# A change to a kernel

A Trainium2 kernel in raw Bass. Each change is traced through the code before it is run; then its result is given, and at the end why.

## The inputs

From the reference program:

~~~python
kernel_name = 'mk_seq_postln_d1_jaxref_r4_1a40e1'
_drawn_inputs = setup_inputs
def setup_inputs(seed: int=0):
    np.random.seed(seed)
    _w = jnp.asarray
    def _L0_attn_setup():
        import jax, jax.numpy as jnp
        import numpy as np
        import math
        B, N, E, D = (4, 2048, 256, 64)
        key = jax.random.key(seed)
        kx, kq, kk, kv, ko = jax.random.split(key, 5)
        x = jax.random.normal(kx, (B, N, E), dtype=jnp.float32)
        wq = jnp.sign(jax.random.normal(kq, (D, E), dtype=jnp.float32)) / math.sqrt(E)
        wk = jnp.sign(jax.random.normal(kk, (D, E), dtype=jnp.float32)) / math.sqrt(E)
        wv = jnp.sign(jax.random.normal(kv, (D, E), dtype=jnp.float32)) / math.sqrt(E)
        wo = jnp.sign(jax.random.normal(ko, (E, D), dtype=jnp.float32)) / math.sqrt(D)
        return {'x': x, 'wq': wq, 'wk': wk, 'wv': wv, 'wo': wo}
    _L0_attn_in = _L0_attn_setup()
    def _L0_ffn_setup():
        import jax, jax.numpy as jnp
        import numpy as np
        D_IN, D_HID = (256, 1024)
        def _ternary(key, shape):
            return jax.random.randint(key, shape, -1, 2).astype(jnp.float32)
        def _tlin(x, w, s):
            return jnp.einsum('bsi,oi->bso', x, w) * s
        key = jax.random.key(seed)
        ks = jax.random.split(key, 12)
        inv = lambda fan: 1.0 / np.sqrt(fan).astype(np.float32)
        return {'x': jax.random.normal(ks[0], (4, 512, D_IN), dtype=jnp.float32), 'w1_w': _ternary(ks[1], (D_HID, D_IN)), 'w1_s': jax.random.uniform(ks[2], (D_HID,), dtype=jnp.float32) * inv(D_IN), 'w2_w': _ternary(ks[3], (D_HID, D_IN)), 'w2_s': jax.random.uniform(ks[4], (D_HID,), dtype=jnp.float32) * inv(D_IN), 'h1_w': _ternary(ks[5], (D_HID, D_HID)), 'h1_s': jax.random.uniform(ks[6], (D_HID,), dtype=jnp.float32) * inv(D_HID), 'h2_w': _ternary(ks[7], (D_HID, D_HID)), 'h2_s': jax.random.uniform(ks[8], (D_HID,), dtype=jnp.float32) * inv(D_HID), 'w3_w': _ternary(ks[9], (D_IN, D_HID)), 'w3_s': jax.random.uniform(ks[10], (D_IN,), dtype=jnp.float32) * inv(D_HID)}
    _L0_ffn_in = _L0_ffn_setup()
    _d = {'L0_attn_x': _L0_attn_in['x'], 'L0_attn_wq': _L0_attn_in['wq'], 'L0_attn_wk': _L0_attn_in['wk'], 'L0_attn_wv': _L0_attn_in['wv'], 'L0_attn_wo': _L0_attn_in['wo'], 'L0_ffn_w1_w': _L0_ffn_in['w1_w'], 'L0_ffn_w1_s': _L0_ffn_in['w1_s'], 'L0_ffn_w2_w': _L0_ffn_in['w2_w'], 'L0_ffn_w2_s': _L0_ffn_in['w2_s'], 'L0_ffn_h1_w': _L0_ffn_in['h1_w'], 'L0_ffn_h1_s': _L0_ffn_in['h1_s'], 'L0_ffn_h2_w': _L0_ffn_in['h2_w'], 'L0_ffn_h2_s': _L0_ffn_in['h2_s'], 'L0_ffn_w3_w': _L0_ffn_in['w3_w'], 'L0_ffn_w3_s': _L0_ffn_in['w3_s']}
    _x0 = _d['L0_attn_x']
    _d['L0_attn_x'] = jax.random.normal(jax.random.fold_in(jax.random.key(seed), 1), (1, 4096, 256), dtype=_x0.dtype)
    del _x0
    return _d
def setup_inputs(seed=0):
    import zlib
    import numpy as np
    out = dict(_drawn_inputs(seed))
    spreads = {}
    factors = {'L0_ffn_w1_w': 8.0,
     'L0_ffn_w1_s': 8.0,
     'L0_ffn_w2_w': 8.0,
     'L0_ffn_w2_s': 8.0,
     'L0_ffn_h1_w': 8.0,
     'L0_ffn_h1_s': 8.0,
     'L0_ffn_h2_w': 8.0,
     'L0_ffn_h2_s': 8.0,
     'L0_ffn_w3_w': 8.0,
     'L0_ffn_w3_s': 8.0}
    for name, (base, spread) in spreads.items():
        noise = np.random.default_rng([zlib.crc32(name.encode()), seed]).standard_normal(out[name].shape)
        drawn = base * np.exp(spread * noise) if base else spread * noise
        out[name] = jnp.asarray(drawn.astype(out[name].dtype))
    for name, factor in factors.items():
        out[name] = (out[name] * factor).astype(out[name].dtype)
    return out
~~~

## The kernel

This version passes the check below. Parts that the changes do not touch are left out, as marked.

~~~python
import math
import concourse.bass as bass
from concourse import mybir
from contextlib import ExitStack
P = 128
TOK, E, D, HID = 4096, 256, 64, 1024
BLK = 512
NB = TOK // BLK
NP = NB // 2
TPB = BLK // P
EC = E // P
HC = HID // P
HALF = HID // 2
KH = HC // 2
EPS = 1e-5
CTX_SCALE = math.sqrt(3.0 / D)
NCST = 4
WCH = 1024
W1_AT, W2_AT = 0, EC * HID
FRONT = [*range(2, NB), 0, 1]
NPROD = 7
USES = 18
# ... lines 23 to 31 stand in the diff
WARM_START, WARM_TR, WARM_L1 = 7, 3, 4
TR1_AFTER = 5
def quarters(p):
    return (0, 1, 2, 3, 4, 5) if p % 2 == 0 else (1, 0, 3, 2, 5, 4)
def homes(p, l):
    a, b, c, d, e, f = quarters(p)
    return (a, b, c, d, e, f) if l == 0 else (f, e, b, a, c, d)
def slot_of(p, u):
    return (u - 2 if p == NP - 1 and u >= 16 else u) % SLOTS
def operand_home(p, u):
    if u < 2 * NPROD:
        x11, x21, x12, x22, t2, _ = homes(p, u // NPROD)
        return (x11, x21, t2, x11, x21, x12, x22)[u % NPROD]
    x11, x21, _, _, t2, c11 = homes(p, 1)
    return (c11, t2, x11, x21)[u - 2 * NPROD]
def build(nc, xT_in, xr_in, wkv_src, wq_in, wo_in, w1_in, w2_in, h1_in, h2_in, w3_src, sc_in, s3_in, out):
    f32, f32r, i32, u16 = mybir.dt.float32, mybir.dt.float32r, mybir.dt.int32, mybir.dt.uint16
    ALU, ACT, AX = mybir.AluOpType, mybir.ActivationFunctionType, mybir.AxisListType
    ctx = ExitStack()
    with ctx:
        def sem(name):
            return ctx.enter_context(nc.semaphore(name))
# ... lines 54 to 56 left out
        def sb(name, shape, dt=f32):
            at = top[0]
            top[0] = at + -(-math.prod(shape[1:]) * width[dt] // 32) * 32
            assert top[0] <= nc.sbuf_usable_end
            return nc.alloc_sbuf_tensor_at(name, shape, dt, offset=at)
        def over(name, at, shape, dt=f32):
            return nc.alloc_sbuf_tensor_at(name, shape, dt, offset=at)
        w12 = sb("w12", [P, 2 * EC * HID], f32r)
        w3_at = top[0]
        w3 = sb("w3", [P, HC, E], f32r)
        ring = sb("ring", [P, SLOTS, KH, HALF], f32r)
        q_at = top[0]
        quarter = [sb(f"quarter{i}", [P, KH, BLK]) for i in range(6)]
        u_at = top[0]
        U = sb("U", [P, 2, KH, BLK])
# ... lines 72 to 80 left out
        junk = sb("junk", [P, 2 * WCH], mybir.dt.uint8)
# ... lines 82 to 84 left out
        sc = sb("sc", [P, 4, HC])
# ... lines 86 to 93 left out
        lowf = sb("lowf", [P, 4, BITS])
# ... lines 95 to 105 left out
        unit = [over(f"unit{i}", unit_at[i], [P, 4, HALF]) for i in range(NU)]
        beside = [over(f"beside{i}", beside_at[i], [P, HALF]) for i in range(NU)]
        scaled = U[:, 1, 2:4, :].rearrange("p a n -> p (a n)").rearrange("p (t e) -> p t e", e=E)
        ps = ctx.enter_context(nc.psum_tensor("ps", [P, 8, BLK], f32))
        A, B = 0, 4
        w12_dram = nc.dram_tensor("w12_dram", (P, 2 * EC * HID), f32, kind="Internal").ap()
        w3_dram = nc.dram_tensor("w3_dram", (P, HC * E), f32, kind="Internal").ap()
        combos = nc.dram_tensor("combos", (P, 2, NPROD, KH, HALF), f32, kind="Internal").ap()
        combo_of = (5, 6, 0, 4, 3, 1, 2)
        wkv_in, cst_in, x_first = sem("wkv_in"), sem("cst_in"), sem("x_first")
        xf_in = [sem(f"xf_in{i}") for i in range(4)]
        w12_relayed = [sem(f"w12_relayed{i}") for i in range(2)]
        w12_in = [sem(f"w12_in{i}") for i in range(2)]
        w3_relayed, w3_in = sem("w3_relayed"), sem("w3_in")
        unit_in = [sem(f"unit_in{i}") for i in range(NU)]
        unit_out = [sem(f"unit_out{i}") for i in range(NU)]
        hidden_relayed = [sem(f"hidden_relayed{l}") for l in range(2)]
        ring_in = [sem(f"ring_in{k}") for k in range(SLOTS)]
        zeros_made, made = sem("zeros_made"), sem("made")
        combo_step, combos_made, bits_done = sem("combo_step"), sem("combos_made"), sem("bits_done")
        flagsum, fsum_done, flag_done = sem("flagsum"), sem("fsum_done"), sem("flag_done")
        kv_ready, kv_out = sem("kv_ready"), sem("kv_out")
        et_ready, et_out = sem("et_ready"), sem("et_out")
        t1_ready, t1_out, t1_split = sem("t1_ready"), sem("t1_out"), sem("t1_split")
        q_ready, qhi_done, qlo_done = sem("q_ready"), sem("qhi_done"), sem("qlo_done")
# ... lines 131 to 137 stand in the diff
        stats_done = [sem(f"stats_done{i}") for i in range(2)]
        aggr_done = [sem(f"aggr_done{i}") for i in range(2)]
        ve_done = [sem(f"ve_done{i}") for i in range(2)]
        rstd_done = [sem(f"rstd_done{i}") for i in range(2)]
        norm_done = [sem(f"norm_done{i}") for i in range(2)]
        tile_scaled = sem("tile_scaled")
        tile_sum = [sem(f"tile_sum{i}") for i in range(2)]
        tile_stats = [sem(f"tile_stats{i}") for i in range(2)]
        tile_aggr = [sem(f"tile_aggr{i}") for i in range(2)]
        tile_ve = [sem(f"tile_ve{i}") for i in range(2)]
        tile_rstd = [sem(f"tile_rstd{i}") for i in range(2)]
        tile_norm = [sem(f"tile_norm{i}") for i in range(2)]
        stored = [sem(f"stored{i}") for i in range(2)]
        def n_prod(L, n, j):
# ... lines 152 to 159 stand in the diff
            return {2: 2 * c + 1, 3: 8 + c, 4: 12 + c, 5: 2 * c}[n]
        def n_copy(L, i, j):
            return 12 * L + 4 * i + j + 1
        def n_add(L, i, j):
            return 12 * L + 4 * i + j + 1
        def n_gelu(L, i, j):
            return 16 * L + 4 * i + j + 1
        def xf_T(b):
            return 16 * (2 if b < 2 else 3 + 2 * ((b - 2) // 4) + (b - 2) // 2 % 2)
        def xf_rows(b):
            return 48 if b < 2 else xf_T(b) + 16
        UNIT_STORED = 32
        def rows_bank(b):
            if b < NB - 2:
                return A + 2 * (b % 2)
            return B + 2 * (b % 2)
# ... lines 176 to 180 left out
        def low_halves(ap):
            return ap.bitcast(u16).rearrange("p (n two) -> p n two", two=2)[:, :, 0]
# ... lines 183 to 187 left out
        def _(sp):
# ... lines 189 to 196 left out
            def load_w12(i):
                at = i * EC * HID
                sp.wait_ge(w12_relayed[i], 16)
                sp.dma_start(w12[:, at:at + EC * HID].bitcast(f32), w12_dram[:, at:at + EC * HID]).then_inc(w12_in[i], 16)
            def relay_hidden(l):
                src = sources[l].rearrange("p (h i n) -> p h i n", h=2, i=KH)[:, :, :, 0:HALF]
                for h in range(2):
                    sp.dma_start(combos[:, l, 5 + h, :, :], src[:, h, :, :]).then_inc(hidden_relayed[l], 16)
            def load_unit(i):
                if i >= 6:
                    sp.wait_ge(l1_tile, 2 * HC * (i - 5))
                src = sources[i // KH].rearrange("p (h i n) -> p h i n", h=2, i=KH)[:, :, i % KH, :]
                sp.dma_start(unit[i][:, :, :].rearrange("p (h a) n -> p h (a n)", h=2), src).then_inc(unit_in[i], 16)
            def store_unit(i):
                sp.wait_ge(combos_made, i + 1)
                sp.dma_start(combos[:, i // KH, 0:4, i % KH, :], unit[i][:, :, :]).then_inc(unit_out[i], 16)
                sp.dma_start(combos[:, i // KH, 4, i % KH, :], beside[i][:, :]).then_inc(unit_out[i], 16)
            def load_ring(g):
                L, n = g // NPROD, g % NPROD
                if g >= SLOTS:
                    sp.wait_ge(prod, n_prod((g - SLOTS) // NPROD, (g - SLOTS) % NPROD, KH - 1))
# ... lines 218 to 223 left out
            def store_block(b):
                sp.wait_ge(norm_done[1], b + 1)
# ... lines 226 to 232 left out
            for dst, src in ((wo[:, :], wo_in), (wq[:, :, :], wq_in), (sc[:, :, :], sc_in), (s3b[:, :], s3_in.partition_broadcast(P))):
                sp.dma_start(dst, src).then_inc(cst_in, 16)
# ... lines 235 to 246 left out
            sp.wait_ge(kv_ready, 5)
            load_rows(0)
            load_unit(2)
            load_w12(0)
            sp.wait_ge(kv_ready, 6)
            load_rows(1)
            load_w12(1)
            load_unit(3)
            store_unit(0)
            store_unit(1)
            load_unit(4)
            relay_hidden(0)
            load_unit(5)
            store_unit(2)
            load_ring(0)
            load_ring(1)
# ... lines 263 to 269 stand in the diff
            load_x(3, 3)
            sp.dma_start(w3_dram, w3_src).then_inc(w3_relayed, 16)
            for p in range(NP):
                g = 2 * NPROD * p
                load_ring(g + 3)
                if p > 0:
                    store_block(2 * p - 2)
                load_ring(g + 4)
                if p > 0:
                    store_block(2 * p - 1)
# ... lines 280 to 285 stand in the diff
                    load_x(2 * p + 3, (2 * p + 3) % 4)
                if p == 0:
                    store_unit(5)
                load_ring(g + 6)
                if p == 0:
                    store_unit(6)
                if p < NP - 1:
                    for b in (2 * p + 2, 2 * p + 3):
                        sp.wait_ge(q_ready, b + 1)
                        load_rows(b)
                for n in range(7, 14 if p == NP - 1 else 17):
                    if p == 0 and n == 8:
                        store_unit(7)
                    load_ring(g + n)
                    if p == 0 and n == 9:
                        sp.wait_ge(w3_relayed, 16)
                        sp.wait_ge(unit_out[5], UNIT_STORED)
                        sp.wait_ge(bits_done, n_bits("sums", 5))
                        sp.dma_start(w3[:, :, :].rearrange("p k e -> p (k e)").bitcast(f32), w3_dram).then_inc(w3_in, 16)
# ... lines 305 to 312 left out
        def _(pool):
# ... lines 314 to 320 left out
            nc.gpsimd.memset(lowf[:, :, :], 0.0).then_inc(made, 1)
            pool.wait_ge(made, 6)
            def combine(i):
                w11, w21, w12_, w22 = (unit[i][:, a, :] for a in range(4))
                pool.wait_ge(unit_in[i], 16)
                pool.wait_ge(bits_done, n_bits("whole", i))
                if i in (4, 5):
                    pool.wait_ge(op_ready, 2)
                if i >= 6:
                    pool.wait_ge(h_made, 2 * HC)
                nc.gpsimd.tensor_tensor(beside[i][:, :], w11, w21, ALU.subtract).then_inc(combo_step, 1)
                pool.wait_ge(combo_step, 3 * i + 1)
                nc.gpsimd.tensor_tensor(w21, w21, w22, ALU.add).then_inc(combo_step, 1)
                pool.wait_ge(combo_step, 3 * i + 2)
                nc.gpsimd.tensor_tensor(w11, w21, w11, ALU.subtract).then_inc(combo_step, 1)
                pool.wait_ge(combo_step, 3 * i + 3)
                nc.gpsimd.tensor_tensor(w12_, w12_, w11, ALU.subtract).then_inc(combos_made, 1)
            def inverse_deviation(ln, n):
                k = (n - ln) % 2
                pool.wait_ge(aggr_done[ln], n)
                nc.gpsimd.tensor_tensor(ve[ln][:, k, :], mv[ln][:, k, :, 1], eps[:, :], ALU.add).then_inc(ve_done[ln], 1)
                pool.wait_ge(ve_done[ln], n)
                nc.gpsimd.tensor_tensor(rstd[ln][:, k, :], ve[ln][:, k, :], nhalf[:, :], ALU.pow).then_inc(rstd_done[ln], 1)
# ... lines 344 to 349 left out
            def quarter_made(p, l, which, c):
                if l == 0:
                    pool.wait_ge(h_made, HC * (2 * p + which // 2) + KH * (which % 2) + c + 1)
                else:
                    pool.wait_ge(gelu_done, n_gelu(2 * p, (0, 1, 3, 2)[which], c))
            def differences(p, l):
                L = 2 * p + l
                x11, _, x12, x22, t2 = (quarter[i] for i in homes(p, l)[:5])
                for c in range(KH):
                    quarter_made(p, l, 0, c)
                    quarter_made(p, l, 2, c)
                    nc.gpsimd.tensor_tensor(x12[:, c, :], x12[:, c, :], x11[:, c, :], ALU.subtract).then_inc(t_done, 1)
                    quarter_made(p, l, 3, c)
                    pool.wait_ge(t_done, n_t(L, 2 * c))
                    if l == 1:
                        pool.wait_ge(lo_done, n_split(p, 5, c))
                    elif p > 0:
                        pool.wait_ge(lo_done, n_split(p - 1, 16, c))
                    else:
                        pool.wait_ge(unit_out[0], UNIT_STORED)
                        pool.wait_ge(bits_done, n_bits("sums", 0))
                    nc.gpsimd.tensor_tensor(t2[:, c, :], x22[:, c, :], x12[:, c, :], ALU.subtract).then_inc(t_done, 1)
            def further_differences(p, l):
                L, u0 = 2 * p + l, NPROD * l
                x11, x21, _, _, t2 = (quarter[i] for i in homes(p, l)[:5])
                for c in range(KH):
                    pool.wait_ge(lo_done, n_split(p, u0, c))
                    pool.wait_ge(t_done, n_t(L, 2 * c + 1))
                    nc.gpsimd.tensor_tensor(x11[:, c, :], t2[:, c, :], x11[:, c, :], ALU.subtract).then_inc(t_done, 1)
                for c in range(KH):
                    pool.wait_ge(lo_done, n_split(p, u0 + 1, c))
                    nc.gpsimd.tensor_tensor(x21[:, c, :], x21[:, c, :], t2[:, c, :], ALU.subtract).then_inc(t_done, 1)
# ... lines 382 to 398 stand in the diff
                    inverse_deviation(0, 2 * p + 2)
                    inverse_deviation(0, 2 * p + 3)
                further_differences(p, 1)
                inverse_deviation(1, 2 * p + 1)
            inverse_deviation_tilewise(1)
        @block.scalar
        def _(act):
            taken = [0]
            def bits(src, s, col):
# ... lines 408 to 423 stand in the diff
                bits(low_halves(w3[:, h * KH:(h + 1) * KH, :].rearrange("p k e -> p (k e)")), 3, h)
            def hi_of_q(b, bank):
                act.wait_ge(q_ready, b + 1)
                if b >= 2:
                    act.wait_ge(op_ready, b - 1)
                if b in (2, 3):
                    act.wait_ge(unit_out[b + 2], UNIT_STORED)
                    act.wait_ge(bits_done, n_bits("sums", b + 2))
                nc.scalar.copy(qs[b % 2][:, :], ps[:, bank, :]).then_inc(qhi_done, 1)
            def hi_of_transposed(b, bank):
                act.wait_ge(tr_ready, b + 1)
                if b in (2, 3):
                    act.wait_ge(unit_out[b + 4], UNIT_STORED)
                for c in range(EC):
                    nc.scalar.copy(x1T[b % 2][:, 0, c, :], ps[:, bank + c, :]).then_inc(trhi_done, 1)
            def silu(beta, j, base):
                act.wait_ge(l1_tile, 2 * HC * beta + 2 * j + 1)
                if beta > 0 or j >= 2:
                    act.wait_ge(h_made, HC * beta + j - 1)
# ... lines 443 to 446 left out
            def slot_free(p, u):
# ... lines 448 to 455 left out
                elif u < 2 * NPROD:
                    act.wait_ge(prod, n_prod(2 * p + u // NPROD, u % NPROD, KH - 1))
                elif u < 16:
                    act.wait_ge(w3a, p + 1)
                elif u == 16:
# ... lines 461 to 463 left out
            def hi(p, u, c):
                L, n = 2 * p + u // NPROD, u % NPROD
                if u >= 2 * NPROD:
                    act.wait_ge(gelu_done, n_gelu(2 * p + 1, u - 2 * NPROD, c))
                elif n in (2, 3, 4, 5):
                    act.wait_ge(t_done, n_t(L, t_of(n, c)))
                elif u < NPROD:
                    beta, at = {0: (2 * p, 0), 1: (2 * p, KH), 6: (2 * p + 1, KH)}[n]
                    act.wait_ge(h_made, HC * beta + at + c + 1)
                else:
                    act.wait_ge(gelu_done, n_gelu(2 * p, {0: 0, 1: 1, 6: 2}[n], c))
                slot_free(p, u)
                nc.scalar.copy(R[slot_of(p, u)][:, 0, c, :], quarter[operand_home(p, u)][:, c, :]).then_inc(hi_done, 1)
            def copy_out(L, i, j):
                act.wait_ge(prod, n_prod(L, (0, 2, 3)[i], j))
                if i == 1:
                    act.wait_ge(gelu_done, n_gelu(L, 0, j))
                elif L > 0:
                    act.wait_ge(gelu_done, n_gelu(L - 1, 3 if i == 0 else 2, j))
                if i == 0 and L == 0:
                    act.wait_ge(unit_out[3], UNIT_STORED)
                if i == 2 and L == 0:
                    act.wait_ge(unit_out[4], UNIT_STORED)
                if i == 2 and L % 2 == 0 and L > 0:
                    act.wait_ge(sum_done[1], L)
                nc.scalar.copy(U[:, 1 if i == 2 else 0, j, :], ps[:, B + j, :]).then_inc(cp_done, 1)
            def gelu(p, l, i, j):
                L, u0 = 2 * p + l, NPROD * l
                x11, x21, x12, x22, t2, c11 = homes(p, l)
                chunk = j if i in (0, 3) else KH + j
                if i == 0:
                    act.wait_ge(add_done, n_add(L, 0, j))
                    src, dst = U[:, 0, j, :], c11
                    if l == 1:
                        act.wait_ge(lo_done, n_split(p, 6, j))
                    elif p > 0:
                        act.wait_ge(lo_done, n_split(p - 1, 17, j))
                    else:
                        for i in range(KH):
                            act.wait_ge(unit_out[i], UNIT_STORED)
                elif i == 1:
                    act.wait_ge(prod, n_prod(L, 4, j))
                    src, dst = ps[:, B + j, :], t2
                    act.wait_ge(lo_done, n_split(p, u0 + 2, j))
                    act.wait_ge(t_done, n_t(L, 15))
                elif i == 2:
                    act.wait_ge(add_done, n_add(L, 1, j))
                    src, dst = U[:, 1, j, :], x11
                    act.wait_ge(lo_done, n_split(p, u0 + 3, j))
                else:
                    act.wait_ge(add_done, n_add(L, 2, j))
                    src, dst = U[:, 0, j, :], x21
                    act.wait_ge(lo_done, n_split(p, u0 + 4, j))
                nc.scalar.activation(quarter[dst][:, j, :], src, ACT.Gelu, scale=sc[:, 2 + l, chunk:chunk + 1]).then_inc(gelu_done, 1)
            def hidden(p, l):
                L, u0 = 2 * p + l, NPROD * l
                more = p < NP - 1
                for j in range(KH):
                    copy_out(L, 0, j)
                    hi(p, u0 + 2, j)
                if L == 0:
                    bits_of_whole(5)
# ... lines 526 to 541 stand in the diff
                        if l == 0:
                            hi_of_q(2 * p + 2 + i, A + i)
                        else:
                            hi_of_transposed(2 * p + 2 + i, A + 2 * i)
# ... lines 546 to 560 stand in the diff
                    for c in range(KH):
                        hi(p, u0 + 9, c)
                for j in range(KH):
                    gelu(p, l, 3, j)
                    if l == 0:
                        hi(p, u0 + 8, j)
                    elif not more:
                        hi(p, u0 + 10, j)
# ... lines 569 to 576 stand in the diff
            for i in range(4):
                bits_of_w12(i)
            act.wait_ge(cst_in, 16 * NCST)
            hi_of_transposed(0, 6)
            for j in range(HC):
                silu(0, j, A)
                if j == 0:
# ... lines 584 to 601 stand in the diff
                if p < NP - 1:
                    beta = 2 * p + 2
                    for j in range(HC):
                        silu(beta, j, B)
                        hi(p, 15 + j // KH, j % KH)
                    for j in range(HC):
                        silu(beta + 1, j, B)
                        if j < KH:
                            hi(p, 17, j)
                        else:
                            hi(p + 1, 0, j - KH)
                    for c in range(KH):
                        hi(p + 1, 1, c)
        @block.vector
        def _(dve):
            def flag_out(s):
# ... lines 618 to 646 left out
            def stats(ln, b, n):
                y = xr[:, b % 4, :].rearrange("p (t e) -> p t e", e=E)
                dve.wait_ge(sum_done[ln], n)
                if n > 2:
                    dve.wait_ge(norm_done[ln], n - 2)
                elif b == 2:
# ... lines 653 to 657 left out
                for q in range(TPB):
                    last = nc.vector.bn_aggr(mv[ln][:, b % 2, q, :], st[ln][:, b % 2, q, :])
                last.then_inc(aggr_done[ln], 1)
            def normalise(ln, b, n):
                y = xr[:, b % 4, :].rearrange("p (t e) -> p t e", e=E)
                dve.wait_ge(rstd_done[ln], n)
                for q in range(TPB):
                    last = nc.vector.tensor_scalar(y[:, q, :], y[:, q, :], mv[ln][:, b % 2, q, 0:1], rstd[ln][:, b % 2, q:q + 1],
                                                   ALU.subtract, ALU.mult)
                last.then_inc(norm_done[ln], 1)
            def gate(p, beta, j, base):
                x11, x21, x12, x22 = homes(p, 0)[:4]
                dst = ((x11, x21), (x12, x22))[beta % 2][j // KH]
                dve.wait_ge(silu_done, HC * beta + j + 1)
                dve.wait_ge(l1_tile, 2 * HC * beta + 2 * j + 2)
                nc.vector.scalar_tensor_tensor(quarter[dst][:, j % KH, :], ps[:, base + (2 * j + 1) % 4, :], sc[:, 1, j:j + 1],
# ... lines 674 to 686 stand in the diff
                dve.wait_ge(cp_done, n_copy(L, 0, j))
                dve.wait_ge(prod, n_prod(L, 1, j))
                nc.vector.tensor_tensor(U[:, 0, j, :], ps[:, A + j, :], U[:, 0, j, :], ALU.add).then_inc(add_done, 1)
            def add_fourth(L, j):
                dve.wait_ge(cp_done, n_copy(L, 2, j))
                dve.wait_ge(prod, n_prod(L, 5, j))
                nc.vector.tensor_tensor(U[:, 1, j, :], ps[:, A + j, :], U[:, 1, j, :], ALU.add).then_inc(add_done, 1)
            def add_third(L, j):
                dve.wait_ge(cp_done, n_copy(L, 1, j))
                dve.wait_ge(prod, n_prod(L, 6, j))
                nc.vector.tensor_tensor(U[:, 0, j, :], ps[:, A + j, :], U[:, 0, j, :], ALU.add).then_inc(add_done, 1)
            def hidden(p, l):
                L, u0 = 2 * p + l, NPROD * l
                more = p < NP - 1
                a, b = 2 * p + 2, 2 * p + 3
                if l == 0 and p > 0:
                    residual2(2 * p - 1)
                    stats(1, 2 * p - 1, 2 * p)
                for j in range(KH):
                    lo(p, u0 + 2, j)
                for j in range(KH + 1):
                    if j < KH:
                        add_first(L, j)
                    if j > 0:
                        lo(p, u0 + 3, j - 1)
# ... lines 712 to 715 left out
                for j in range(KH):
                    lo(p, u0 + 4, j)
                if l == 1 and more:
                    normalise(0, b, b)
                for j in range(KH):
                    lo(p, u0 + 5, j)
# ... lines 722 to 726 left out
                            lo_of_transposed(a + i, A + 2 * i)
                for j in range(KH):
                    lo(p, u0 + 6, j)
                for j in range(KH + 1):
                    if j < KH:
                        add_fourth(L, j)
                    if j > 0:
                        lo(p, u0 + 7, j - 1)
                if p == 0 and l == 1:
                    flag_out(3)
                if l == 0 and more:
                    residual1(a, B)
                    residual1(b, B + 2)
                if l == 1 and not more:
                    for c in range(KH):
                        lo(p, u0 + 8, c)
# ... lines 743 to 749 stand in the diff
                    if j > 0 and l == 0:
                        lo(p, u0 + 8, j - 1)
                    if j > 0 and l == 1 and not more:
                        lo(p, u0 + 10, j - 1)
                if l == 0 and more:
                    stats(0, a, a)
                    stats(0, b, b)
            nc.vector.memset(zeros[:, :], 0.0).then_inc(zeros_made, 1)
            for f in range(NB):
                dve.wait_ge(kv_ready, f + 1)
                if f >= 2:
                    dve.wait_ge(et_ready, f - 1)
                nc.vector.tensor_copy(kv[f % 2][:, :], ps[:, f % 2, :]).then_inc(kv_out, 1)
            dve.wait_ge(et_ready, NB)
            nc.vector.tensor_copy(ET[:, :, :], ps[0:D, 2, 0:D].unsqueeze(1).broadcast_to([D, 2, D])).then_inc(et_out, 1)
            dve.wait_ge(t1_ready, 1)
# ... lines 766 to 771 left out
            def normalised_tilewise(ln, b, add, early):
# ... lines 773 to 777 left out
                for q in range(TPB):
# ... lines 779 to 785 left out
                    elif ln == 0:
# ... lines 787 to 789 left out
            def attention_residual(q, y):
                dve.wait_ge(*((op_tile, q + 1) if q < TPB - 1 else (op_ready, 1)))
                return nc.vector.tensor_tensor(y, ps[:, q, 0:E], y, ALU.add)
            def down_residual(q, y):
                dve.wait_ge(w3b, NP - 1 + q + 1)
                nc.vector.tensor_tensor(scaled[:, q, :], tail_rows(q), s3b[:, :], ALU.mult).then_inc(tile_scaled, 1)
                dve.wait_ge(tile_scaled, q + 1)
                return nc.vector.tensor_tensor(y, scaled[:, q, :], y, ALU.add)
            dve.wait_ge(xf_in[0], xf_rows(0))
            normalised_tilewise(0, 0, attention_residual, TPB - 1)
            flag_out(0)
            lo_of_transposed(0, 6)
            residual1(1, 4)
            dve.wait_ge(cst_in, 16 * NCST)
            for j in range(HC):
# ... lines 805 to 818 stand in the diff
                hidden(p, 1)
                if p < NP - 1:
                    beta = 2 * p + 2
                    for j in range(HC):
                        gate(p + 1, beta, j, B)
                        lo(p, 15 + j // KH, j % KH)
                    residual2(2 * p)
                    stats(1, 2 * p, 2 * p + 1)
                    normalise(1, 2 * p, 2 * p + 1)
                    for j in range(HC):
                        gate(p + 1, beta + 1, j, B)
                        if j < KH:
                            lo(p, 17, j)
                        else:
                            lo(p + 1, 0, j - KH)
                    for c in range(KH):
                        lo(p + 1, 1, c)
# ... lines 836 to 840 left out
        def _(pe):
            def q_products(b, chunks, bank):
                xt = xr[:, (b + 2) % 4 if b < 2 else b % 4, :].rearrange("p (t c n) -> p t c n", c=EC, t=TPB)
                for c in chunks:
# ... lines 845 to 883 left out
            def transposes(b, bank, tilewise=False):
                if not tilewise:
                    pe.wait_ge(norm_done[0], b)
# ... lines 887 to 895 left out
            def flag_sum(s):
                pe.wait_ge(bits_done, (n_bits("w12", 3), n_bits("sums", KH - 1), n_bits("sums", NU - 1), n_bits("w3", 1))[s])
                at = lowf[:, :, :].rearrange("p s c -> p (s c)") if s == 3 else lowf[:, s, :]
# ... lines 899 to 908 left out
            def l1_free(beta, t):
                p = beta // 2
                if t >= 4:
                    u = t - 4
                    pe.wait_ge(silu_done if u % 2 == 0 else h_made, HC * beta + u // 2 + 1)
                elif beta % 2 == 1:
                    pe.wait_ge(h_made, HC * beta)
                elif beta > 0:
                    pe.wait_ge(gelu_done, n_gelu(2 * p - 1, 1, t))
            def l1(beta, base, view, side=None):
                for t in range(2 * HC):
                    j, at = t // 2, (W1_AT, W2_AT)[t % 2]
                    l1_free(beta, t)
                    for c in range(EC):
# ... lines 923 to 926 left out
                        w = view(w12[:, at + c * HID + j * P:at + c * HID + (j + 1) * P])
# ... lines 928 to 933 left out
            def bank_free(p, l, n, j):
                L = 2 * p + l
                if n == 0 and l == 0:
                    if j == 0:
                        pe.wait_ge(h_made, 2 * HC * (p + 1))
# ... lines 939 to 941 left out
                elif n == 0:
# ... lines 943 to 945 left out
                elif n == 1 and l == 0:
                    if j == 0:
                        if p == 0:
                            pe.wait_ge(h_made, 2 * HC)
                        else:
                            pe.wait_ge(w3_used, 2 * p)
                elif n == 1:
                    pe.wait_ge(add_done, n_add(L - 1, 2, j))
                elif n in (2, 3, 4):
                    pe.wait_ge(cp_done, n_copy(L, n - 2, j))
                elif n == 5:
                    pe.wait_ge(add_done, n_add(L, 0, j))
                    if p < NP - 1 and j == 0:
                        if l == 0:
                            pe.wait_ge(qlo_done, 2 * p + 4)
                        else:
                            pe.wait_ge(trlo_done, EC * (2 * p + 4))
                else:
                    pe.wait_ge(add_done, n_add(L, 1, j))
            def product(p, l, n, view):
                L, u = 2 * p + l, NPROD * l + n
# ... lines 967 to 973 stand in the diff
                    if j == 0:
                        pe.wait_ge(ring_in[g % SLOTS], 16 * (g // SLOTS + 1))
                    for k in range(KH):
                        if j == 0:
                            pe.wait_ge(lo_done, n_split(p, u, k))
                        w = view(ring[:, g % SLOTS, k, j * P:(j + 1) * P])
                        for part in range(2):
                            last = nc.tensor.matmul(ps[:, bank + j, :], w, view(R[slot_of(p, u)][:, part, k, :]),
                                                    start=n in (0, 1, 5) and k == 0 and part == 0,
                                                    stop=n in (1, 4, 6) and k == KH - 1 and part == 1, skip_group_check=True)
                    last.then_inc(prod, 1)
            def hidden(p, l, view):
                L = 2 * p + l
                more = p < NP - 1
                a, b = 2 * p + 2, 2 * p + 3
# ... lines 989 to 1012 left out
            def w3_half(b, half, view):
# ... lines 1014 to 1020 left out
                elif first:
# ... lines 1022 to 1027 left out
                for x in range(KH):
                    for y in range(TPB):
                        k, q = (x, y) if not tail else (y, x)
                        if not tail and y == 0 or tail and x == 0:
                            pe.wait_ge(lo_done, n_split(p, u, k))
                        w = view(w3[:, at + k, :])
# ... lines 1034 to 1054 left out
            energy(NB - 1)
            q_products(0, (1,), 6)
            pe.wait_ge(et_out, 1)
            nc.tensor.matmul(ps[:, 3, 0:E], ET[:, :, :].rearrange("p a d -> p (a d)"), wo[:, :],
                             start=True, stop=True).then_inc(t1_ready, 1)
            q_products(1, (0, 1), 7)
            pe.wait_ge(made, 6)
            attention_out(0, lambda q: ps[:, q, 0:E], tilewise=True)
            attention_out(1, lambda q: ps[:, 4 + q // 2, q % 2 * E:(q % 2 + 1) * E])
            transposes(0, 6, tilewise=True)
            flag_sum(0)
            keep_clock(WARM_L1, 1)
            load_flag(0)
            def first_l1(view):
                def side(t):
                    if t == 2 * TR1_AFTER + 1:
# ... lines 1071 to 1077 stand in the diff
                l1(1, A, view, flag_side)
            either(0, first_l1)
            load_flag(1)
            either(1, lambda view: hidden(0, 0, view))
            load_flag(2)
            either(2, lambda view: hidden(0, 1, view))
            load_flag(3)
            def rest(view):
                for p in range(NP):
                    if p > 0:
                        hidden(p, 0, view)
                        hidden(p, 1, view)
                    if p < NP - 1:
                        l1(2 * p + 2, B, view)
                        w3_half(2 * p, 0, view)
                        w3_half(2 * p, 1, view)
# ... lines 1094 to 1100 left out
def kernel(**inputs):
# ... lines 1102 to 1107 left out
    arrays = {
# ... lines 1109 to 1115 left out
        "h1T": get("ffn_h1_w").T.reshape(HC, P, HID).transpose(1, 0, 2).reshape(P, HC * HID),
        "h2T": get("ffn_h2_w").T.reshape(HC, P, HID).transpose(1, 0, 2).reshape(P, HC * HID),
        "w3T": get("ffn_w3_w").T.reshape(HC, P, E).transpose(1, 0, 2).reshape(P, HC * E),
        "scales": np.stack([get("ffn_" + n).reshape(HC, P) for n in ("w1_s", "w2_s", "h1_s", "h2_s")]).transpose(2, 0, 1),
# ... lines 1120 to 1123 left out
    args = [nc.dram_tensor("in_" + n, a.shape, mybir.dt.from_np(a.dtype), kind="ExternalInput").ap() for n, a in arrays.items()]
# ... lines 1125 to 1128 left out
~~~

## The check

Each version is built for the chip and then run in the instruction-level simulator with its race detector on. The run must end, and the outputs must be finite and agree with the reference within bounds. A version can fail by a data race, a semaphore race, a deadlock, NaN or inf, wrong values, a read of memory that it has not written, or a refusal by the build. The simulator fills memory that was never written with NaN and refuses most reads of bytes that still belong to an earlier tile.

## Change 1, to the kernel above

~~~diff
--- before.py
+++ after.py
@@ -23,9 +23,9 @@
 SLOTS = 3
 NU = 2 * KH
 BITS = 3 * KH
-BIT_ORDER = [("whole", 0), ("sums", 0), ("whole", 1), ("sums", 1), *[("w12", i) for i in range(4)],
-             ("whole", 2), ("whole", 3), ("sums", 2), ("sums", 3), ("whole", 4), ("sums", 4), ("whole", 5), ("whole", 6),
-             ("whole", 7), ("sums", 5), ("sums", 6), ("sums", 7), ("w3", 0), ("w3", 1)]
+BIT_ORDER = [("whole", 0), ("whole", 1), ("sums", 0), ("sums", 1), *[("w12", i) for i in range(4)],
+             ("whole", 2), ("whole", 3), ("sums", 2), ("sums", 3), *[("whole", i) for i in range(4, NU)],
+             *[("sums", i) for i in range(4, NU)], ("w3", 0), ("w3", 1)]
 def n_bits(what, i):
     upto = BIT_ORDER.index((what, i)) + 1
     return sum(2 if kind == "sums" else 1 for kind, _ in BIT_ORDER[:upto])
@@ -131,7 +131,7 @@
         op_tile, op_ready, tr_ready = sem("op_tile"), sem("op_ready"), sem("tr_ready")
         trhi_done, trlo_done = sem("trhi_done"), sem("trlo_done")
         l1_tile, silu_done, h_made = sem("l1_tile"), sem("silu_done"), sem("h_made")
-        t_done, hi_done, hi_early, lo_done = sem("t_done"), sem("hi_done"), sem("hi_early"), sem("lo_done")
+        t_done, hi_done, lo_done = sem("t_done"), sem("hi_done"), sem("lo_done")
         prod, cp_done, add_done, gelu_done = sem("prod"), sem("cp_done"), sem("add_done"), sem("gelu_done")
         w3a, w3c, w3b, w3_used = sem("w3a"), sem("w3c"), sem("w3b"), sem("w3_used")
         sum_done = [sem(f"sum_done{i}") for i in range(2)]
@@ -152,8 +152,6 @@
             return 4 * (NPROD * L + n) + j + 1
         def n_split(p, u, c):
             return KH * (USES * p + u) + c + 1
-        def n_hi(p, u, c):
-            return n_split(p, u, c) - 2 * KH
         def n_t(L, i):
             return 16 * L + i + 1
         def t_of(n, c):
@@ -263,7 +261,6 @@
             store_unit(3)
             load_ring(2)
             load_unit(6)
-            store_unit(4)
             load_unit(7)
             relay_hidden(1)
             load_x(2, 2)
@@ -280,6 +277,8 @@
                     if p < NP - 1:
                         sp.wait_ge(stored[0], 16 * p)
                         load_x(2 * p + 2, (2 * p + 2) % 4)
+                if p == 0:
+                    store_unit(4)
                 load_ring(g + 5)
                 if 0 < p < NP - 1:
                     sp.wait_ge(stored[1], 16 * p)
@@ -382,17 +381,17 @@
             combine(0)
             combine(1)
             inverse_deviation_tilewise(0)
+            inverse_deviation(0, 1)
+            pool.wait_ge(norm_done[0], 1)
             combine(2)
-            inverse_deviation(0, 1)
             combine(3)
-            combine(4)
             for p in range(NP):
                 differences(p, 0)
                 if p > 0:
                     inverse_deviation(1, 2 * p)
                 further_differences(p, 0)
                 if p == 0:
-                    for i in range(5, NU):
+                    for i in range(KH, NU):
                         combine(i)
                 differences(p, 1)
                 if p < NP - 1:
@@ -408,16 +407,18 @@
                 if taken[0]:
                     act.wait_ge(bits_done, taken[0])
                 taken[0] += 1
-                nc.scalar.activation(junk[:, 0:src.shape[1]], src, ACT.Copy, accum_out=lowf[:, s, col:col + 1]).then_inc(bits_done, 1)
+                n = math.prod(src.shape[1:])
+                dst = junk[:, 0:n] if len(src.shape) == 2 else junk[:, 0:n].rearrange("p (a n) -> p a n", a=src.shape[1])
+                nc.scalar.activation(dst, src, ACT.Copy, accum_out=lowf[:, s, col:col + 1]).then_inc(bits_done, 1)
             def bits_of_w12(i):
                 act.wait_ge(w12_in[i // EC], 16)
                 bits(low_halves(w12[:, i * WCH:(i + 1) * WCH]), 0, i)
             def bits_of_whole(i):
                 act.wait_ge(unit_in[i], 16)
-                bits(low_halves(unit[i][:, :, :].rearrange("p a n -> p (a n)")), 1 + i // KH, 3 * (i % KH))
+                bits(unit[i][:, 0:3:2, :].bitcast(u16).rearrange("p a (n two) -> p a n two", two=2)[:, :, :, 0], 1 + i // KH, 3 * (i % KH))
             def bits_of_sums(i):
                 act.wait_ge(combos_made, i + 1)
-                bits(low_halves(unit[i][:, 0:3, :].rearrange("p a n -> p (a n)")), 1 + i // KH, 3 * (i % KH) + 1)
+                bits(low_halves(unit[i][:, :, :].rearrange("p a n -> p (a n)")), 1 + i // KH, 3 * (i % KH) + 1)
                 bits(low_halves(beside[i][:, :]), 1 + i // KH, 3 * (i % KH) + 2)
             def bits_of_w3(h):
                 act.wait_ge(w3_in, 16)
@@ -526,16 +527,18 @@
                 for j in range(KH):
                     gelu(p, l, 0, j)
                     hi(p, u0 + 3, j)
+                if L == 0:
+                    bits_of_whole(6)
                 for j in range(KH):
                     copy_out(L, 1, j)
                     hi(p, u0 + 4, j)
                 if L == 0:
-                    bits_of_whole(6)
+                    bits_of_whole(7)
                 for j in range(KH):
                     copy_out(L, 2, j)
                     hi(p, u0 + 5, j)
                 if L == 0:
-                    bits_of_whole(7)
+                    bits_of_sums(4)
                     bits_of_sums(5)
                 if more:
                     for i in range(2):
@@ -546,15 +549,15 @@
                 for j in range(KH):
                     gelu(p, l, 1, j)
                     hi(p, u0 + 6, j)
+                if L == 0:
+                    bits_of_sums(6)
+                    bits_of_sums(7)
                 if L == 1:
                     for h in range(2):
                         bits_of_w3(h)
                 for j in range(KH):
                     gelu(p, l, 2, j)
                     hi(p, u0 + 7, j)
-                if L == 0:
-                    bits_of_sums(6)
-                    bits_of_sums(7)
                 if l == 1 and not more:
                     for c in range(KH):
                         hi(p, u0 + 8, c)
@@ -569,8 +572,8 @@
             act.wait_ge(made, 6)
             nc.scalar.activation(rstd[1][:, 0, 0:1], ones[:, :], ACT.Silu)
             bits_of_whole(0)
+            bits_of_whole(1)
             bits_of_sums(0)
-            bits_of_whole(1)
             hi_of_q(0, 6)
             hi_of_q(1, 7)
             bits_of_sums(1)
@@ -584,18 +587,20 @@
                     bits_of_whole(2)
                 if j == 2:
                     bits_of_whole(3)
-                if j == 5:
-                    bits_of_sums(2)
                 if j == 6:
                     hi_of_transposed(1, 6)
+                if j >= KH:
+                    hi(0, 0, j - KH)
             for j in range(HC):
                 silu(1, j, A)
                 if j == 0:
+                    bits_of_sums(2)
+                if j < KH:
+                    hi(0, 1, j)
+                if j == 4:
                     bits_of_sums(3)
-                if j == 2:
+                if j == 6:
                     bits_of_whole(4)
-                if j == 7:
-                    bits_of_sums(4)
             for p in range(NP):
                 hidden(p, 0)
                 hidden(p, 1)
@@ -674,13 +679,7 @@
                                                sg[:, j % 2, :], ALU.mult, ALU.mult).then_inc(h_made, 1)
             def lo(p, u, c):
                 r = R[slot_of(p, u)]
-                if p == 0 and u < 2:
-                    chunks = KH * u + c + 1
-                    dve.wait_ge(h_made, chunks)
-                    nc.vector.tensor_copy(r[:, 0, c, :], quarter[operand_home(p, u)][:, c, :]).then_inc(hi_early, 1)
-                    dve.wait_ge(hi_early, chunks)
-                else:
-                    dve.wait_ge(hi_done, n_hi(p, u, c))
+                dve.wait_ge(hi_done, n_split(p, u, c))
                 nc.vector.tensor_tensor(r[:, 1, c, :], quarter[operand_home(p, u)][:, c, :], r[:, 0, c, :].bitcast(f32),
                                         ALU.subtract).then_inc(lo_done, 1)
             def add_first(L, j):
@@ -743,7 +742,7 @@
                     for c in range(KH):
                         lo(p, u0 + 9, c)
                 for j in range(KH + 1):
-                    if L == 0 and j == KH - 1:
+                    if L == 0 and j == 1:
                         flag_out(2)
                     if j < KH:
                         add_third(L, j)
@@ -805,14 +804,19 @@
                 gate(0, 0, j, A)
                 if j == 0:
                     stats(0, 1, 1)
-                if j == 4:
+                if j == 2:
                     normalise(0, 1, 1)
+                if j > KH:
+                    lo(0, 0, j - KH - 1)
                 if j == 7:
                     lo_of_transposed(1, 6)
             for j in range(HC):
                 gate(0, 1, j, A)
-                lo(0, j // KH, j % KH)
-                if j == 4:
+                if j == 0:
+                    lo(0, 0, KH - 1)
+                elif j <= KH:
+                    lo(0, 1, j - 1)
+                if j == 6:
                     flag_out(1)
             for p in range(NP):
                 hidden(p, 0)
@@ -967,7 +971,7 @@
                 g = NPROD * L + n
                 bank = B if n in (0, 2, 3, 4) else A
                 for j in range(KH):
-                    if L == 0 and n == 6 and j == KH - 1:
+                    if L == 0 and n == 6 and j == 2:
                         pe.wait_ge(sum_done[0], 3)
                         flag_sum(2)
                     bank_free(p, l, n, j)
@@ -1071,7 +1075,7 @@
                         pe.wait_ge(trlo_done, EC)
                         transposes(1, 6)
                 def flag_side(t):
-                    if t == HC:
+                    if t == HC + 4:
                         pe.wait_ge(trlo_done, 2 * EC)
                         flag_sum(1)
                 l1(0, A, view, side)
~~~

### Trace

1. Hunks in order.
- BIT_ORDER is permuted (thresholds of `bits_done`).
- `hi_early` and `n_hi` go.
- SP: `store_unit(4)` moves from before `load_unit(7)` to between `load_ring(4)` and `load_ring(5)`.
- Pool: `inverse_deviation(0, 1)` and a `norm_done[0]` wait precede `combine(2)`; `combine(4)` moves after `further_differences(0, 0)`.
- ACT `bits`: 3-D sources; `whole` reads unit slices 0 and 2, `sums` reads all four plus `beside`.
- ACT hidden: `bits_of_whole(6)`, `(7)` earlier; `bits_of_sums(4)` comes in after the `copy_out(L, 2, j)` loop; sums 6, 7 move up.
- ACT prologue: whole(1) before sums(0); `hi(0, 0)`, `hi(0, 1)` are new in the silu loops; sums(4) leaves.
- DVE: `lo` always waits on `hi_done`; `flag_out(2)` at j = 1; prologue lo calls shifted; `flag_out(1)` at j = 6.
- PE: `flag_sum(2)` at j = 2; `flag_sum(1)` at t = 12.

2. Does the issue order of `bits` match BIT_ORDER? ACT issues whole 0, 1, sums 0, 1, w12 0–3, whole 2, 3, sums 2 (silu(1) j = 0), sums 3 (j = 4), whole 4 (j = 6), whole 5, 6, 7, sums 4, 5, 6, 7, w3 0, 1. The list reads identically, each sums counting 2. Closed: the thresholds are exact.

3. Is every weight still tested? `relay_hidden` copies columns 0:HALF of h = 0, 1. With `unit` viewed `p (h a) n`, these are slices 0 and 2, which are exactly `0:3:2`. The other stored operands are unit slices 0:4 after `combine` and `beside`, all read by the new sums. Closed by `combos[:, i // KH, 0:4, ...]`.

4. Shapes and legality. whole: [128, 2, 512] of u16, partition in dim 0, later steps inside the row. Its output is junk[:, 0:1024] as [128, 2, 512]. sums: 4 × 512 = 2048 elements, and junk holds 2 × 1024 = 2048 bytes. Successive junk and lowf writes are serialized by `act.wait_ge(bits_done, taken[0])`. Closed.

5. Counts of `hi_done`: hi now runs u = 0 (4), u = 1 (4), u = 2 and so on, so n_split(0, 0, 0) = 1, n_split(0, 2, 0) = 9, and n_split(1, 0, 0) = 73 after 18 uses of 4. `lo` waits the same numbers. DVE runs lo(0,0,0..2) at j = 5, 6, 7, lo(0,0,3) at the second loop's j = 0, lo(0,1,0..3) at j = 1..4, so `lo_done` climbs in order. The printed part of `slot_free` does not show its p = 0 branch, so nothing is taken from it.

6. Does the prologue deadlock? ACT hi(0,0,0) at j = 4 needs h_made ≥ 1, already given. `hi_of_transposed(1, 6)` at j = 6 needs the transposes at t = 11, which need norm_done[0] = 1. DVE normalises at j = 2, after stats at j = 0, with rstd from Pool, whose `inverse_deviation(0, 1)` needs only aggr_done. Pool then passes its norm_done wait and combines 2 and 3, whose whole bits come at ACT j = 0 and 2. `flag_sum(1)` at t = 12 of l1(1) needs sums 3, issued after silu(1, 4), which needs tile t = 8. No cycle.

7. Does moving `store_unit(4)` hang? load_ring(3) and load_ring(4) need products 0 and 1 of L = 0. store_unit(4) needs combos_made ≥ 5, so combine(4), after both difference routines; these need h_made, lo_done of u = 0, 1 and unit_out[0]. None needs product 2. ACT `copy_out(0, 2, j)` waits `unit_out[4]` and product 3, both reachable. combine(5..7) need whole 5..7, which ACT issues without needing unit_out[5]. Closed.

8. `flag_sum(2)` at j = 2 needs sum_done[0] ≥ 3, given by `residual1(a, B)`, `residual1(b, B + 2)` before add_third, and sums 7, issued after gelu 1 and the u = 6 splits. Neither waits on product 6. DVE `flag_out(2)` at j = 1 follows add_third(0, 0), which of product 6 needs only j = 0. Closed for liveness; the bank used by flag_sum is left out.

9. Is unit 4 still intact when `bits_of_sums(4)` reads it? Other overlays are visible through their guards: w3's load waits `unit_out[5]` and bits sums 5; the quarter written as t2 waits `unit_out[0]` and sums 0; qs waits `unit_out[b + 2]` and sums b + 2. `copy_out` has `if i == 2 and L == 0: act.wait_ge(unit_out[4], UNIT_STORED)` before it writes `U[:, 1, j, :]`. The addresses (`unit_at`, `beside_at`) are left out. The sizes fit: U[:, 1] is 4 × 512 × 4 = 8192 bytes, one unit; qs has 2048 bytes, one `beside`. `combine` for i in (4, 5) waits op_ready before its first write, to `beside`, which fits `beside` 4 and 5 on qs. So unit[4] lying on U[:, 1] is the reading these guards support.

10. The old order on that storage: sums(4) was issued at silu(1, 7), and whole(5), whole(6) then waited on `bits_done` past it, before copy_out(0, 2). The read was complete before the overwrite.

11. The new order: `for j in range(KH): copy_out(L, 2, j)` runs first, writing U[:, 1, 0..3, :], and then `bits_of_sums(4)` reads unit[4][:, :, :]. The only waits before this read are combos_made ≥ 5 and bits_done. combos_made was met long before, and bits_done = whole 7 says nothing of U. The read therefore follows the overwrite and covers activation bytes.

12. Does anything order that read against DVE? `add_fourth(0, j)` waits cp_done ≥ n_copy(0, 2, j) = 9 + j and prod ≥ n_prod(0, 5, j), then writes `U[:, 1, j, :]`. The cp_done increments come from copies issued ahead of the sums read. hi(0, 5, j), which product 5 needs, is also issued ahead of it. Neither the copies nor `hi(0, 5, j)` follows the sums(4) read. So an ACT read and a DVE write of the same bytes are unordered; the Trainium skill's architecture page says engines run independently and synchronize only through semaphores. This follows to a failure.

13. What of values? A flag summed from activation low halves becomes nonzero. How `either` treats a nonzero flag is left out; choosing the other view could still yield right numbers, so wrong values are not established.

14. Remaining places: qs in `hi_of_q(2)` and `(3)` waits sums 4, 5, issued just before it, so no self-deadlock. For units 6, 7 on x1T, `hi_of_transposed(2, ..)` runs in L = 1, after flag_sum(2) has waited on sums 7 and PE has then made the transposes. Closed. w3's load still waits sums 5. t2 and unit 0 still wait sums 0.

15. Weighing: liveness, counts, shapes and coverage hold. The one fault is `bits_of_sums(4)` placed behind `copy_out(0, 2, j)` on U[:, 1], with `add_fourth` free to write during the read. It rests on an overlay inferred from the `unit_out[4]` guard. The forecast is a data race between the ACT read of unit[4] and the DVE write of U[:, 1], ahead of any possible wrong value.

Verdict before the run: it fails with a data race (chance of passing: 14 in 100).

### Result

The version read memory that it had not written, or went out of bounds.

~~~text
RuntimeError: Attempt to read data for sbuf tensor unit4_99 (id: 56) accessed memory that's potentially conflicting with
  - U_58 (line 61, 
~~~

## Trying a fix

Step 11 of the trace found this fault. The refused read of unit4_99 is the one made by `bits_of_sums(4)`, and U_58 is the tensor `U`, whose second half the copies of `copy_out(L, 2, j)` have already overwritten.

~~~diff
--- before.py
+++ after.py
@@ -535,9 +535,9 @@
                 if L == 0:
                     bits_of_whole(7)
+                    bits_of_sums(4)
                 for j in range(KH):
                     copy_out(L, 2, j)
                     hi(p, u0 + 5, j)
                 if L == 0:
-                    bits_of_sums(4)
                     bits_of_sums(5)
                 if more:
~~~

The unit 4 read now precedes the copies, and the read of `beside` 4 waits for its `bits_done`. `BIT_ORDER` still matches: whole 7, sums 4, sums 5. The new risk is a hang on `combos_made` at 5, but `combine(4)` needs only early splits, `h_made`, whole 4 and earlier stores, none behind product 3's copy. Left-out overlays for units 1 and 2, whose sums also moved, could still hide a second fault. Chance of passing: 84 in 100.

The patched version passed the check.

The run confirms that reading unit 4 before the copies suffices in the simulator; it was not run on a chip. This cures the fault and gives up the late `bits_of_sums(4)`: ACT now waits for `combos_made` ahead of `copy_out(0, 2, 0)`. "needs only" is false: `op_ready` and `norm_done[0]` count too. "units 1 and 2, whose sums also moved" is false for unit 1, and the overlays of both are a guess. The message names only `U`; that unit 4 lies on its second half is inferred from the `unit_out[4]` guard, since `unit_at` is left out.

## Why change 1 failed

The rule comes from the check's text and the message: the simulator refuses most reads of bytes owned by another tensor. No semaphore could have helped at the place that change 1 gave `bits_of_sums(4)`, because the read followed the overwrite in ACT's own order.

A chip would sum low halves of the products copied into `U` instead of those of unit 4's slices, so the flag could be wrong; what `either` then does is left out.

The trace in hindsight. Steps 9 to 11 reached the cause. The false steps are 12 and 15, and 13 did not correct them. Step 12 treated the unordered `add_fourth` write as the failure and step 15 forecast "a data race". It assumed without checking that a race would be met before the stale read. The check's text says that the simulator "refuses most reads of bytes that still belong to an earlier tile", and step 11 had a read of bytes taken over by another name on every schedule. Ranking that fault first gives the refused read that the run reported. Step 13 weighed only wrong values and never asked about ownership of the bytes.

The race in step 12 does not exist by the printed waits. Step 12 looked only at the waits inside `add_fourth` and left out DVE's own order: DVE runs `lo(p, u0 + 6, j)` for every j before its first `add_fourth`. Each of these waits on `hi_done` from `hi(p, u0 + 6, j)`, which ACT issues after `bits_of_sums(5)`, and the `act.wait_ge(bits_done, taken[0])` in that call waits for the sums 4 read to complete. So the write by `add_fourth` was ordered after the read, and step 15's "free to write during the read" is false as well.

To carry over. When a change moves a read of an overlaid buffer, find the first write under the other name and place both in issue order; if the write comes first, by one engine's own order or through a semaphore, forecast the refused read for most reads (the check's text says most, not all), ahead of any race with a later writer.
